# A change to a kernel

A Trainium2 kernel in raw Bass. Each change is traced through the code before it is run; then its result is given, and at the end why.

## The inputs

From the reference program:

~~~python
kernel_name = 'mk_prb_d2_jaxref_r8_8ee8a2'
~~~

The reference program's inputs, by name, type and shape:

~~~text
L0_attn_x: float32 [4, 1024, 128]
L0_attn_Wq: float32 [128, 128]
L0_attn_Wk: float32 [128, 128]
L0_attn_Wv: float32 [128, 128]
L0_attn_Wo: float32 [128, 128]
L0_ffn_gate_w: float32 [128, 8]
L0_ffn_gate_b: float32 [8]
L0_ffn_w1: float32 [8, 128, 256]
L0_ffn_b1: float32 [8, 256]
L0_ffn_w2: float32 [8, 128, 256]
L0_ffn_b2: float32 [8, 256]
L0_ffn_wg: float32 [8, 256, 256]
L0_ffn_bg: float32 [8, 256]
L0_ffn_w3: float32 [8, 256, 128]
L0_ffn_b3: float32 [8, 128]
L1_attn_Wq: float32 [128, 128]
L1_attn_Wk: float32 [128, 128]
L1_attn_Wv: float32 [128, 128]
L1_attn_Wo: float32 [128, 128]
L1_ffn_ln_g: float32 [128]
L1_ffn_ln_b: float32 [128]
L1_ffn_abel_w: float32 [128, 128]
L1_ffn_abel_b: float32 [128]
L1_ffn_gate_w_moe: float32 [128, 8]
L1_ffn_gate_b_moe: float32 [8]
L1_ffn_w1: float32 [8, 128, 512]
L1_ffn_b1: float32 [8, 512]
L1_ffn_w2: float32 [8, 512, 128]
L1_ffn_b2: float32 [8, 128]
L1_ffn_gens: float32 [3, 128, 128]
L1_ffn_mix_w: float32 [256, 1]
L1_ffn_mix_b: float32 [1]
~~~

## The kernel

This version passes the check below. Parts that the changes do not touch are left out, as marked.

~~~python
from contextlib import ExitStack, contextmanager
import concourse.bass as bass
from concourse import mybir
F32 = mybir.dt.float32
BF16 = mybir.dt.bfloat16
F32R = mybir.dt.float32r
U32 = mybir.dt.uint32
ALU = mybir.AluOpType
ACT = mybir.ActivationFunctionType
AX = mybir.AxisListType
P = 128
NEG = -1.0e30
EPS = 1e-5
TILE = 512
SQUARINGS = 7
DEGREE = 8
class Count:
    def __init__(self, eng, sem, start=0):
        self.eng, self.sem, self.start, self.n = eng, sem, start, 0
    def mark(self, ins):
        self.n += 1
        ins.then_inc(self.sem, 1)
    def settle(self):
        self.eng.wait_ge(self.sem, self.start + self.n)
# ... lines 25 to 60 left out
def two_layers(nc, x, a0_wq, a0_wk, a0_wv, a0_wo, f0_gw, f0_gb, f0_w1, f0_b1, f0_w2, f0_b2, f0_wg, f0_bg,
               f0_w3, f0_b3, a1_wq, a1_wk, a1_wv, a1_wo, ln_g, ln_b, abel_w, abel_b, f1_gw, f1_gb,
               f1_w1, f1_b1, f1_w2, f1_b2, gens, mix_w, mix_b, out):
    BATCH, T, D = x.shape
    N_EXP, _, F0 = f0_w1.shape
# ... lines 66 to 68 left out
    GH = 4
    GROUPS = HEADS // GH
    N = BATCH * T
    NBLK, BLK = N // P, T // P
    NTILE = N // TILE
    QT = TILE // P
# ... lines 75 to 79 left out
    TILES = (2 * N + N_EXP * (TILE - 1)) // TILE
# ... lines 81 to 83 left out
    with ctx:
        sb = lambda name, shape, dt, c=ctx: c.enter_context(nc.sbuf_tensor(name, shape, dt))
        sem = lambda name, c=None: nc.alloc_semaphore(name=name)
        ps = ctx.enter_context(nc.psum_tensor("ps", [P, 8, TILE], F32))
        X = sb("X", [P, NBLK, D], F32)
        XN = sb("XN", [P, NBLK, D], F32)
        ATT = sb("ATT", [P, NBLK, D], F32)
# ... lines 91 to 99 left out
        before = sb("before", [P, P], F32)
# ... lines 101 to 109 left out
        FF0, FF1 = F0 // P, F1 // P
# ... lines 111 to 122 left out
        x_in = sem("x_in")
        zeroed = sem("zeroed")
        x_blocks = x.rearrange("b (j p) d -> b p j d", p=P)
        ROW_PARTS = 3 * HD * HEADS * T
# ... lines 127 to 138 left out
        def steps(eng, count, step):
# ... lines 140 to 146 left out
        def pipeline(eng, count, ahead=None, now=None, behind=None, first=None, last=None):
            def step(s, slot, has_last, has_next):
                for work, at, there in ((first, s + 1, has_next), (behind, s - 1, has_last),
                                        (ahead, s + 1, has_next), (now, s, True), (last, s + 1, has_next)):
                    if work and there:
                        work(at, slot if work is now else 1 - slot)
            for work in (first, ahead, last):
                if work:
                    work(0, 0)
            steps(eng, count, step)
            if behind:
                behind(count - 1, (count - 1) % 2)
        with phase() as c:
            vec_rows = sb("vec_rows", [NVEC, P], F32, c)
            A = sb("A", [P, 2, NROT, D], F32, c)
            small_in, pool_steps, gens_in, pe_round, dve_round = (
                sem(n, c) for n in ("small_in", "pool_steps", "gens_in", "pe_round", "dve_round"))
# ... lines 164 to 177 left out
            def _(sp):
                for b in range(BATCH):
                    sp.dma_start(X[:, b * BLK:(b + 1) * BLK, :], x_blocks[b]).then_inc(x_in, 16)
                for dst, src in small[0::2]:
                    sp.dma_start(dst, src).then_inc(small_in, 16)
                sp.wait_ge(small_in, 16 * len(small))
                sp.wait_ge(x_in, 16 * BATCH)
            @block.scalar
            def _(act):
                act.dma_start(E[:, 0], gens.rearrange("g p d -> p g d")).then_inc(gens_in, 16)
                for dst, src in small[1::2]:
                    act.dma_start(dst, src).then_inc(small_in, 16)
# ... lines 190 to 217 left out
            def _(pe):
                pe.wait_ge(pool_steps, POOL_READY)
                pe.wait_ge(dve_round, 1)
                for i in range(NROT):
                    m = pe.transpose(ps[:, 0, i * D:(i + 1) * D], A[:, 0, i, :], ident[:])
                m.then_inc(pe_round, 1)
                for k in range(DEGREE - 1):
                    pe.wait_ge(dve_round, 2 + k)
                    for i in range(NROT):
                        m = pe.matmul(ps[:, 0, i * D:(i + 1) * D], A[:, 1, i, :], E[:, 0, i, :],
                                      start=True, stop=True)
                    m.then_inc(pe_round, 1)
                pe.wait_ge(dve_round, DEGREE + 1)
                for i in range(NROT):
                    m = pe.transpose(ps[:, 1, i * D:(i + 1) * D], E[:, 0, i, :], ident[:])
                m.then_inc(pe_round, 1)
                pe.wait_ge(small_in, 16 * len(small))
                pe.transpose(ps[:, 2, 0:NVEC], vec_rows[:], ident[0:NVEC, 0:NVEC]).then_inc(pe_round, 1)
# ... lines 236 to 265 left out
        with phase() as c:
# ... lines 267 to 270 left out
            parts = sb("parts", [P, 2, 3, 2, TILE], BF16, c)
# ... lines 272 to 276 left out
            parts_stored, v_stored, rows_kept = ([sem(f"{n}{i}", c) for i in range(2)]
                                                 for n in ("parts_stored", "v_stored", "rows_kept"))
            (dve_steps, stats_written, moments_ready, dev_ready, xn_ready, turned, xnt_out, qk_ready, qk_out, v_ready,
             v_out, g_ready, g_out, rest_ready, middle_ready, parts_ready, vpad_set) = (sem(n, c) for n in (
# ... lines 281 to 286 left out
            def _(sp):
# ... lines 288 to 290 left out
                def store(t, slot):
# ... lines 292 to 295 left out
                    for qk in range(2):
                        dst = parts_of(qk, (t - slot) * (ROW_PARTS // 2))
                        for part in range(3):
                            sp.dma_start(dst[part, :, :, slot * TILE:(slot + 1) * TILE].rearrange("d h t -> h d t"),
                                         parts[:, slot, part, qk, :]).then_inc(parts_stored[slot], 16)
# ... lines 301 to 310 left out
            def _(pool):
                pool.memset(vpad[:], 0.0).then_inc(vpad_set, 1)
                pool.wait_ge(vpad_set, 1)
                pool.memset(vpad[:, :, :, :, HD:HD + 1], 1.0).then_inc(vpad_set, 1)
            @block.tensor
            def _(pe):
                def turn(t, slot):
                    pe.wait_ge(xn_ready, t + 1)
                    pe.wait_ge(xnt_out, t + 1)
                    for j in range(QT):
                        m = pe.transpose(ps[:, 0, j * P:(j + 1) * P], xn[:, slot, j, :], ident[:])
                    m.then_inc(turned, 1)
                def products(t, slot):
                    pe.wait_ge(xnt_out, t + 2)
                    for qk, w in enumerate((W["wq0"], W["wk0"])):
                        pe.wait_ge(qk_out, t * 2 + qk + 1)
                        pe.matmul(ps[:, 2 + qk, :], w[:], xnt[:, slot], start=True, stop=True).then_inc(qk_ready, 1)
                    for bank, w, width, ready, out_of in ((4, gw[0], N_EXP, g_ready, g_out),
                                                          (1, W["wv0"], D, v_ready, v_out)):
                        pe.wait_ge(out_of, t + 1)
                        for j in range(QT):
                            m = pe.matmul(ps[:, bank, j * width:(j + 1) * width], xnt[:, slot, j * P:(j + 1) * P],
                                          w[:], start=True, stop=True)
                        m.then_inc(ready, 1)
                pipeline(pe, NTILE, now=products, last=turn)
            @block.scalar
            def _(act):
# ... lines 338 to 340 left out
                def take_rows(t, slot):
                    act.wait_ge(turned, t + 1)
                    act.activation(xnt[:, slot], ps[:, 0, :], ACT.Copy).then_inc(xnt_out, 1)
# ... lines 344 to 356 left out
                def middle_part(t, slot):
                    act.wait_ge(rest_ready, t + 1)
                    act.activation(parts[:, slot, 1], rest[:, slot], ACT.Copy).then_inc(middle_ready, 1)
# ... lines 360 to 364 left out
            def _(dve):
# ... lines 366 to 375 left out
                def take_rest(t, slot):
                    dve.wait_ge(qk_out, t * 2 + 4)
                    dve.tensor_tensor(rest[:, slot], qkf[:, slot], parts[:, slot, 0], ALU.subtract).then_inc(rest_ready, 1)
                    dve.wait_ge(g_ready, t + 1)
                    dve.tensor_tensor(
                        logits[:, tile_blocks(t), :], ps[:, 4, 0:QT * N_EXP].rearrange("p (j e) -> p j e", j=QT),
                        gb[0][:].unsqueeze(1).to_broadcast([P, QT, N_EXP]), ALU.add).then_inc(g_out, 1)
# ... lines 383 to 388 left out
        def squarings(first, end):
            pairs = [ps[:, 1 + k, 0:NROT * D] for k in range(2)]
            def multiply(pe, k, e_ready, e_out):
                if k > first:
                    pe.wait_ge(e_out, k - first)
                if k < SQUARINGS:
                    for out, a, b in ((pairs[0], 1, 0), (pairs[1], 0, 1)):
                        for i in range(NROT):
                            dst = out[:, i * D:(i + 1) * D]
# ... lines 398 to 406 left out
            def take(act, k, e_ready, e_out):
                act.wait_ge(e_ready, k - first + 1)
# ... lines 409 to 418 left out
        def route(layer, rounds, multiply, take, sync=None, gpsimd=None):
            with phase() as c:
# ... lines 421 to 430 left out
                dve_steps, gap_ready, exp_ready, member_ready, counted = (
                    sem(f"{n}{layer}", c) for n in ("dve_steps_r", "gap_ready", "exp_ready", "member_ready",
                                                    "counted"))
                e_ready, e_out = sem(f"e_ready{layer}", c), sem(f"e_out{layer}", c)
# ... lines 435 to 442 left out
                def _(act):
                    for k in rounds:
                        if k - rounds[0] == EARLY:
                            act.wait_ge(gap_ready, 1)
                            act.activation(rank[:], rank[:], ACT.Exp).then_inc(exp_ready, 1)
                        take(act, k, e_ready, e_out)
                @block.tensor
                def _(pe):
                    for k in rounds:
                        if k - rounds[0] == EARLY:
                            pe.wait_ge(member_ready, 1)
                            rows = member[:].rearrange("p n e -> p (n e)")
                            pe.matmul(ps[:, 0, 0:CELLS], before[:], rows, start=True, stop=True)
                            pe.matmul(ps[:, 0, CELLS:2 * CELLS], ones[:], rows, start=True, stop=True)\
                                .then_inc(counted, 1)
                        multiply(pe, k, e_ready, e_out)
                @block.vector
                def _(dve):
# ... lines 461 to 470 left out
                    dve.tensor_tensor(member[:], hot[:, 0], hot[:, 1], ALU.add).then_inc(member_ready, 1)
# ... lines 472 to 501 left out
        def clear_slots(pool, layer):
            pool.dma_start(x_slots[layer].rearrange("(p r) d -> p r d", p=P),
                           zeros[:].unsqueeze(1).to_broadcast([P, TILES * TILE // P, D])).then_inc(zeroed, 16)
        def scatter_rows(pool, layer, scattered):
            pool.wait_ge(zeroed, 16 * (layer + 1))
            for k in range(2):
                for n in range(NBLK):
                    pool.indirect_dma_start(
                        x_slots[layer], bass.IndirectOffsetOnAxis(ap=slot_of[:, k, n:n + 1], axis=0),
                        XN[:, n, :], None, bounds_check=TILES * TILE - 1).then_inc(scattered, 16)
        def gather_rows(pool, layer, dst, gathered, picked):
            per = 2 * TILE // P
            for t in range(NTILE + 1):
                if t < NTILE:
                    for k in range(2):
                        for n in range(t * TILE // P, (t + 1) * TILE // P):
                            pool.indirect_dma_start(
                                dst[:, k, n, :], None, y_slots[layer],
                                bass.IndirectOffsetOnAxis(ap=slot_of[:, k, n:n + 1], axis=0),
                                bounds_check=TILES * TILE - 1).then_inc(gathered[t % 2], 16)
# ... lines 522 to 524 left out
        with phase() as c:
# ... lines 526 to 537 left out
            unit_in = [sem(f"unit_in{g}", c) for g in range(GROUPS)]
            rows_set, rows_steps = sem("rows_set", c), sem("rows_steps", c)
# ... lines 540 to 565 left out
            (rows_clear, score_ready, exp_done, max_ready, bank_free, pv_done, o_out, o_turned,
             shift_ready, shift_turned, shift_out, shift_in, dve_steps) = (
                sem(n, c) for n in (
# ... lines 569 to 571 left out
            rows_used, scattered = sem("rows_used", c), sem("scattered", c)
# ... lines 573 to 577 left out
            STEPS = [(qt, kb) for qt in range(2) for kb in range(4 * (qt + 1))]
            NS = len(STEPS)
            LAST_RETURN_STEP, RETURN_STEP, SHIFT_STEP = 1, 5, 7
            work = [4 - max(0, kb - 4 * qt) for qt, kb in STEPS]
# ... lines 582 to 609 left out
            def _(sp):
                def store_shift(b, g):
                    sp.wait_ge(shift_out, b * GROUPS + g + 1)
                    sp.dma_start(qs[g][96:99].rearrange("r h t -> r (h t)"), shift_t[:]).then_inc(shift_in, 16)
                store_shift(0, 0)
                with sp.Fori(0, BATCH - 1) as b:
                    for g in range(GROUPS):
                        store_shift(*after(b, g, 1))
                        sp.wait_ge(pv_done, b * (GROUPS * NS) + (g + 1) * NS + 2)
                        load(sp, b + 1, g)
                for g in range(GROUPS - 1):
                    store_shift(BATCH - 1, g + 1)
                sp.wait_ge(shift_in, 16 * NU)
            @block.gpsimd
            def _(pool):
                pool.sem_inc(rows_clear, GROUPS)
                clear_slots(pool, 0)
                scatter_rows(pool, 0, scattered)
                clear_slots(pool, 1)
                with pool.Fori(0, BATCH - 1) as b:
                    for g in range(GROUPS):
                        pool.wait_ge(pv_done, b * (GROUPS * NS) + (g + 1) * NS + 2)
                        pool.sem_inc(rows_used, 1)
                        pool.memset(qs[g][96:99].bitcast(U32), 0).then_inc(rows_clear, 1)
                pool.wait_ge(scattered, 16 * 2 * NBLK)
            @block.tensor
            def _(pe):
                def loaded(b, g):
                    pe.wait_ge(unit_in[g], b * UNIT_LOADS + UNIT_LOADS)
                    pe.wait_ge(rows_clear, b * GROUPS + g + 1)
                def first_pass(uses, b, g, lo, hi):
                    for i in range(lo, hi):
# ... lines 642 to 645 left out
                        dst = ps[:, bank, :]
# ... lines 647 to 664 left out
                def scores(b, g, s, pair):
# ... lines 666 to 669 left out
                    for i in range(2):
                        h = 2 * pair + i
                        dst = ps[:, 2 + 2 * (k % 2) + i, :]
# ... lines 673 to 675 left out
                        if kb >= 4 * qt:
                            m = pe.matmul(dst[:, 0:P], identb[:], mask_k[:], start=False, stop=True)
# ... lines 678 to 690 left out
                def unit(b, g, has_last=True, has_next=True, has_after=True, missing=0):
# ... lines 692 to 695 left out
                    for s in range(NS):
                        edges = cuts[s]
                        ahead = has_next if s < NS // 2 else has_after
                        bn, gn, off = ahead_of(s, b, g)
                        if s == NS // 2 and ahead:
                            loaded(bn, gn)
                        def first_pass_part(i):
                            if ahead:
# ... lines 704 to 722 left out
                loaded(0, 0)
                first_pass(uses, 0, 0, 0, NC)
                turn_shift(uses, 0, 0)
                loaded(0, 1)
                first_pass(uses, 0, 1, 0, HALFC)
                unit(0, 0, has_last=False)
                with pe.Fori(0, BATCH - 1) as b:
# ... lines 730 to 737 left out
            def _(act):
                def take_output(b, g, qt):
# ... lines 740 to 742 left out
                    act.activation(o_sb[:], ps[:, 6, :], ACT.Copy).then_inc(o_out, 1)
# ... lines 744 to 761 left out
                with act.Fori(0, BATCH - 1) as b:
# ... lines 763 to 768 left out
            def _(dve):
# ... lines 770 to 777 left out
                def take_output(uses, cnt, b, g, qt):
# ... lines 779 to 784 left out
                    dst = ATT[:, bass.ds(blk, 4), g * 32:(g + 1) * 32].rearrange("p q (h d) -> p q h d", h=GH)
                    dve.tensor_tensor(dst, o[:, :, :, 0:HD], sums[:, qt].unsqueeze(3).to_broadcast([P, 4, GH, HD]),
                                      ALU.mult).then_inc(bank_free, 1)
                def make_shift(uses, cnt, b, g):
# ... lines 789 to 792 left out
                    cnt.mark(dve.tensor_scalar(shift[:, 0], m[:, :, 0:BLK], -1.0, None, ALU.mult))
                    cnt.settle()
                    cnt.mark(dve.scalar_tensor_tensor(shift_rest[:], m[:, :, 0:BLK], -1.0, shift[:, 0],
                                                      ALU.mult, ALU.subtract))
# ... lines 797 to 799 left out
                    dve.tensor_tensor(shift[:, 2], shift_rest[:], shift[:, 1], ALU.subtract).then_inc(shift_ready, 1)
                def take_shift(uses, b, g, first=False):
# ... lines 802 to 804 left out
                    if not first:
# ... lines 806 to 835 left out
                take_shift(uses, 0, 0, first=True)
                reduce(uses, 0, 1, 0, HALFC)
                unit(0, 0, has_last=False)
                with dve.Fori(0, BATCH - 1) as b:
# ... lines 840 to 844 left out
        def tile_traffic(sp, layer, loads, used, y_out, y_sb, y_stored, sp_steps):
            early, middle, late = loads
            turns = (TILES - 2) // 2
            def wait(sem, count):
                sp.wait_ge(sem, count)
                sp.sem_inc(sp_steps, 1)
            def load(group, s, slot, wait=lambda: None):
# ... lines 852 to 854 left out
                tensors, loaded = group
                for dst, src in tensors(e, slot, rows):
                    sp.dma_start(dst, src).then_inc(loaded[slot], 16)
# ... lines 858 to 861 left out
            def step(s, slot, has_last=True, more=True):
                if more:
                    load(early, s + 2, slot, lambda: wait(*used[0](s)))
                if has_last:
                    store(s - 1, 1 - slot)
                    if more or s + 1 < TILES:
# ... lines 868 to 874 left out
            step(0, 0, has_last=False)
            with sp.Fori(0, turns) as i:
                for j in (1, 2):
                    step(i * 2 + j, j % 2)
            for s in range(2 * turns + 1, TILES):
                step(s, s % 2, more=False)
            store(TILES - 1, (TILES - 1) % 2)
            for slot in range(2):
                sp.wait_ge(y_stored[slot], 16 * ((TILES + 1 - slot) // 2) + 16)
        def split_matmul(pe, out, a, b, start, stop):
# ... lines 885 to 890 stand in the diff
            w3 = sb("w3", [P, 2, FF0, D], F32, c)
            vec0 = sb("vec0", [P, 2, PER0], F32, c)
# ... lines 893 to 898 stand in the diff
            y = sb("y", [P, 2, QT, D], F32, c)
            rows_in, gate_in, down_in = ([sem(f"{n}{i}_c", c) for i in range(2)]
                                         for n in ("rows_in", "gate_in", "down_in"))
            y_stored = [sem(f"y_stored{i}", c) for i in range(2)]
# ... lines 903 to 909 stand in the diff
                one = lambda ap, e: ap[bass.ds(e, 1)].squeeze(0)
                early = lambda e, slot, rows: (
                    (xs[:, slot], rows), (w12[:, slot, 0], one(f0_w1, e)), (w12[:, slot, 1], one(f0_w2, e)))
                middle = lambda e, slot, rows: (
                    (vec0[:, slot], vecs[:, bass.ds(e * PER0, PER0)]),
                    (wg[:, slot], one(f0_wg, e).rearrange("(f p) g -> p f g", p=P)))
                late = lambda e, slot, rows: (
                    (w3[:, slot], one(f0_w3, e).rearrange("(f p) g -> p f g", p=P)),
                    (b3[:, slot], one(f0_b3, e).partition_broadcast(P)))
# ... lines 919 to 924 stand in the diff
                    pe.wait_ge(rows_in[slot], (s - slot) * 24 + 48)
                    pe.wait_ge(xt_ready, s + 1)
                    for j in range(QT):
# ... lines 928 to 948 stand in the diff
                    pe.wait_ge(silu_ready, s * FF0 + 2 * FF0)
                    pe.wait_ge(y_out, s + 1)
                    for j in range(QT):
                        for f in range(FF0):
                            m = pe.matmul(ps[:, 6, j * P:(j + 1) * P], act_out[:, slot, f, j * P:(j + 1) * P],
                                          w3[:, slot, f, :], start=(f == 0), stop=(f == FF0 - 1))
                    m.then_inc(y_ready, 1)
                pipeline(pe, TILES, up, gated, behind=down, first=turn)
            @block.scalar
# ... lines 958 to 964 stand in the diff
                        act.wait_ge(x12_ready, s * FF0 + f + 1)
                        act.activation(x1[:, slot, f, :], ps[:, f, :], ACT.Identity, bias=vec0[:, slot, f:f + 1])\
                            .then_inc(x1_ready, 1)
                def silu(s, slot):
                    for go in range(FF0):
                        act.wait_ge(g_ready, s * FF0 + go + 1)
                        act.activation(act_out[:, slot, go, :], ps[:, 4 + go, :], ACT.Silu,
                                       bias=vec0[:, slot, 2 * FF0 + go:2 * FF0 + go + 1]).then_inc(silu_ready, 1)
                act.sem_inc(xt_ready, 1)
                act.sem_inc(silu_ready, FF0)
                pipeline(act, TILES, first, silu, first=take_rows)
            @block.vector
            def _(dve):
# ... lines 978 to 986 stand in the diff
                    dve.tensor_tensor(y[:, slot], ps[:, 6, :].rearrange("p (j d) -> p j d", j=QT),
# ... lines 988 to 994 stand in the diff
        with phase() as c:
            att = sb("att", [P, 2, QT, D], F32, c)
            att_t = sb("att_t", [P, TILE], F32, c)
            x1 = sb("x1b", [P, 2, QT, D], F32, c)
            xn = sb("xnb", [P, 2, QT, D], F32, c)
            xm = sb("xmb", [P, 2, QT, D], F32, c)
            xn_t = sb("xn_t", [P, 2, TILE], F32, c)
            xm_t = sb("xm_t", [P, 2, TILE], F32, c)
            stats = sb("stats1", [P, QT, 6], F32, c)
            moments = sb("moments1", [P, QT, 2], F32, c)
            dev = sb("dev1", [P, QT], F32, c)
            rstd = sb("rstd1", [P, QT], F32, c)
            att_in, xn_kept, xm_kept, rows_kept, gathered = (
                [sem(f"{n}{i}_d", c) for i in range(2)]
                for n in ("att_in", "xn_kept", "xm_kept", "rows_kept", "gathered"))
            (rows_picked, att_turned, att_out, wo_ready, x1_out, sum_steps, norm_steps, stats_written, moments_ready,
             dev_ready, xn_ready, xn_turned, xn_out, xm_ready, xm_turned, xm_out, g_ready, g_out) = (
                sem(f"{n}_d", c) for n in (
# ... lines 1013 to 1015 left out
            sp_steps = sem("sp_steps_d", c)
# ... lines 1017 to 1019 left out
            def _(sp):
                def load(t, slot):
                    sp.dma_start(att[:, slot], ATT[:, tile_blocks(t), :]).then_inc(att_in[slot], 16)
                def keep(t, slot):
# ... lines 1024 to 1028 left out
                    sp.sem_inc(sp_steps, 1)
# ... lines 1030 to 1035 left out
                with sp.Fori(0, NTILE // 2 - 1) as i:
# ... lines 1037 to 1046 left out
            def _(pool):
                gather_rows(pool, 0, picked, gathered, rows_picked)
            @block.tensor
            def _(pe):
# ... lines 1051 to 1076 left out
                pipeline(pe, NTILE, first=attention_out, behind=norms_turned)
            @block.scalar
            def _(act):
                def take_attention(t, slot):
                    act.wait_ge(att_turned, t + 1)
                    act.activation(att_t[:], ps[:, 0, :], ACT.Copy).then_inc(att_out, 1)
# ... lines 1083 to 1086 left out
                def take_norms(t, slot):
                    act.wait_ge(xn_turned, t + 1)
                    act.wait_ge(xn_kept[slot], (t - slot) * 8 + 16)
                    act.activation(xn_t[:, slot], ps[:, 2, :], ACT.Copy).then_inc(xn_out, 1)
# ... lines 1091 to 1097 left out
                pipeline(act, NTILE, first=take_attention, behind=take_norms, now=roots)
            @block.vector
            def _(dve):
                def first_sum(t, slot):
                    cnt = Count(dve, sum_steps, t * SUM_STEPS)
                    dve.wait_ge(wo_ready, t + 1)
                    cnt.mark(dve.tensor_tensor(x1[:, slot], ps[:, 1, :].rearrange("p (j d) -> p j d", j=QT),
                                               X[:, tile_blocks(t), :], ALU.add))
# ... lines 1106 to 1108 left out
                    for k in range(2):
                        for j in range(QT):
                            n = bass.ds(t * QT + j, 1)
                            cnt.mark(dve.scalar_tensor_tensor(
                                x1[:, slot, j, :], picked[:, k, n, :].squeeze(1), share[:, k, n], x1[:, slot, j, :],
                                ALU.mult, ALU.add))
                        cnt.settle()
                def norms(t, slot):
                    cnt = Count(dve, norm_steps, t * NORM_STEPS)
                    moments_of(dve, cnt, lambda j: x1[:, slot, j, :], stats, moments, QT, stats_written)
                    dve.sem_inc(moments_ready, 1)
                    dve.wait_ge(dev_ready, t * 2 + 1)
                    scale_rows(dve, cnt, lambda j: x1[:, slot, j, :], lambda j: xn[:, slot, j, :], moments, dev,
# ... lines 1122 to 1126 left out
                    cnt.mark(dve.tensor_tensor(X[:, tile_blocks(t), :], x1[:, slot], xn[:, slot], ALU.add))
# ... lines 1128 to 1134 left out
                def gate_logits(t, slot):
                    dve.wait_ge(g_ready, t + 1)
                    dve.tensor_tensor(
                        logits[:, tile_blocks(t), :], ps[:, 4, 0:QT * N_EXP].rearrange("p (j e) -> p j e", j=QT),
                        gb[1][:].unsqueeze(1).to_broadcast([P, QT, N_EXP]), ALU.add).then_inc(g_out, 1)
                dve.sem_inc(x1_out, 1)
                dve.sem_inc(g_out, 1)
                pipeline(dve, NTILE, first=first_sum, behind=gate_logits, now=norms)
        route(1, *squarings(4, SQUARINGS + NROT - 1))
        with phase() as c:
# ... lines 1145 to 1155 left out
            (slice_in, t_ready, t_out, dve_steps, qk_ready, qk_out, v_ready, v_out, s_ready, bias_ready, p_ready,
             o_ready, o_out, y_ready, y_out, scattered) = (sem(f"{n}_a", c) for n in (
# ... lines 1158 to 1166 left out
            def _(sp):
                sp.dma_start(xn_b[:], XNT[:, 0:T]).then_inc(slice_in, 16)
                with sp.Fori(0, BATCH - 1) as b:
                    sp.wait_ge(v_ready, b * 2 + 2)
                    sp.dma_start(xn_b[:], XNT[:, bass.ds(b * T + T, T)]).then_inc(slice_in, 16)
            @block.gpsimd
            def _(pool):
                scatter_rows(pool, 1, scattered)
                pool.wait_ge(scattered, 16 * 2 * NBLK)
            @block.tensor
            def _(pe):
                with pe.Fori(0, BATCH) as b:
                    def turn(n, blocks):
# ... lines 1180 to 1198 left out
                    def scores(qb):
# ... lines 1200 to 1203 left out
                        for kt in range(1 + qb // 4):
                            w = min(TILE, n_keys - kt * TILE)
                            last = (kt == qb // 4)
                            m = pe.matmul(ps[:, bank + kt, 0:w], q_t[:, qb * P:(qb + 1) * P],
                                          k_t[:, kt * TILE:kt * TILE + w], start=True, stop=not last)
                            if last:
# ... lines 1210 to 1219 left out
                    for qb in range(BLK):
                        pe.wait_ge(p_ready, b * BLK + qb + 3)
                        for h in range(1 + qb // HALF):
                            turn(T_P[qb] + h, [p_sb[:, qb % 2, kb * P:(kb + 1) * P]
# ... lines 1224 to 1236 left out
            def _(act):
# ... lines 1238 to 1240 left out
                with act.Fori(0, BATCH) as b:
                    for i in range(4):
                        act.wait_ge(qk_ready, b * 4 + i + 1)
                        dst = q_t if i < 2 else k_t
                        act.activation(dst[:, i % 2 * TILE:(i % 2 + 1) * TILE], ps[:, 4 + i, :], ACT.Copy)\
# ... lines 1246 to 1253 left out
                    for qb in range(BLK):
                        if qb + 1 < BLK:
                            exponentials(qb + 1)
                        for h in range(1 + qb // HALF):
# ... lines 1258 to 1260 left out
                            act.activation(p_t[:, qb % 2, h * HALF:h * HALF + n, :],
                                           ps[:, use % 2, 0:n * P].rearrange("p (k q) -> p k q", k=n), ACT.Copy)\
# ... lines 1263 to 1266 left out
                        act.activation(o_t[:], ps[:, 2, 0:P], ACT.Copy).then_inc(o_out, 1)
            @block.vector
            def _(dve):
                dve.sem_inc(y_out, 1)
                with dve.Fori(0, BATCH) as b:
# ... lines 1272 to 1276 left out
                    def maximum(qb):
# ... lines 1278 to 1282 left out
                        dve.tensor_scalar(bias[:, qb:qb + 1], top[:, qb:qb + 1], -SC, None, ALU.mult)\
                            .then_inc(bias_ready, 1)
                    def finish(qb):
                        dve.wait_ge(y_ready, b * BLK + qb + 1)
                        rows = X[:, bass.ds(b * BLK + qb, 1), :].squeeze(1)
                        dve.scalar_tensor_tensor(rows, ps[:, 3, 0:D], rden[:, qb:qb + 1], rows, ALU.mult, ALU.add)\
# ... lines 1289 to 1300 left out
                    assert cnt.n == DVE_STEPS
        with phase() as c:
            u1 = sb("u1", [P, 2, F1], F32, c)
            u2 = sb("u2", [P, 2, FF1, D], F32, c)
            vec1 = sb("vec1", [P, 2, PER1], F32, c)
            b2 = sb("b2", [P, 2, D], F32, c)
            xs = sb("xs1", [P, 2, QT, D], F32, c)
            xt = sb("xt1", [P, 2, TILE], F32, c)
            u1_parts = sb("u1_parts", [P, 2, 2, F1], F32R, c)
            xt_parts = sb("xt_parts1", [P, 2, 2, TILE], F32R, c)
            hid = sb("hid", [P, 2, FF1, TILE], F32, c)
            y = sb("y1", [P, 2, QT, D], F32, c)
            rows_in, vecs_in, down_in, y_stored = ([sem(f"{n}{i}_e", c) for i in range(2)]
                                                   for n in ("rows_in", "vecs_in", "down_in", "y_stored"))
            u1_split, xt_split = sem("u1_split", c), sem("xt_split", c)
            (t_ready, xt_ready, h_ready, gelu_ready, y_ready, y_out) = (
                sem(f"{n}_e", c) for n in ("t_ready", "xt_ready", "h_ready", "gelu_ready", "y_ready", "y_out"))
            sp_steps = sem("sp_steps_e", c)
            block = c.enter_context(nc.Block())
            @block.sync
            def _(sp):
                one = lambda ap, e: ap[bass.ds(e, 1)].squeeze(0)
                early = lambda e, slot, rows: ((xs[:, slot], rows), (u1[:, slot], one(f1_w1, e)))
                middle = lambda e, slot, rows: ((vec1[:, slot], vecs[:, bass.ds(e * PER1 + FIRST1, PER1)]),)
                late = lambda e, slot, rows: (
                    (u2[:, slot], one(f1_w2, e).rearrange("(f p) g -> p f g", p=P)),
                    (b2[:, slot], one(f1_b2, e).partition_broadcast(P)))
                used = (lambda s: (h_ready, s * FF1 + FF1), lambda s: (gelu_ready, s * FF1 + 2 * FF1))
                tile_traffic(sp, 1, ((early, rows_in), (middle, vecs_in), (late, down_in)), used, y_out, y, y_stored,
# ... lines 1330 to 1346 stand in the diff
                    pe.wait_ge(rows_in[slot], (s - slot) * 16 + 32)
                    pe.wait_ge(xt_ready, s + 1)
                    for j in range(QT):
# ... lines 1350 to 1356 stand in the diff
                        split_matmul(pe, ps[:, f, :], u1_parts[:, slot, :, f * P:(f + 1) * P], xt_parts[:, slot],
                                     True, True).then_inc(h_ready, 1)
                def down(s, slot):
                    pe.wait_ge(down_in[slot], (s - slot) * 16 + 32)
                    pe.wait_ge(gelu_ready, s * FF1 + 2 * FF1)
                    pe.wait_ge(y_out, s + 1)
                    for j in range(QT):
                        for f in range(FF1):
# ... lines 1365 to 1371 stand in the diff
                    act.wait_ge(t_ready, s + 1)
                    for dst in (xt[:, slot], xt_parts[:, slot, 0]):
                        m = act.activation(dst, ps[:, 7, :], ACT.Identity, scale=vec("ln_g"), bias=vec("ln_b"))
                    m.then_inc(xt_ready, 1)
                def hidden(s, slot):
                    act.wait_ge(vecs_in[slot], (s - slot) * 8 + 16)
                    for f in range(FF1):
                        act.wait_ge(h_ready, s * FF1 + f + 1)
                        act.activation(hid[:, slot, f, :], ps[:, f, :], ACT.Gelu, bias=vec1[:, slot, f:f + 1])\
                            .then_inc(gelu_ready, 1)
                act.sem_inc(xt_ready, 1)
                act.sem_inc(gelu_ready, FF1)
                pipeline(act, TILES, ahead=hidden, first=take_rows)
            @block.vector
            def _(dve):
                def result(s, slot):
                    dve.wait_ge(y_ready, s + 1)
                    dve.wait_ge(y_stored[slot], (s - slot) * 8 + 16)
                    dve.tensor_tensor(y[:, slot], ps[:, 6, :].rearrange("p (j d) -> p j d", j=QT),
                                      b2[:, slot].unsqueeze(1).to_broadcast([P, QT, D]), ALU.add).then_inc(y_out, 1)
                def split(s, slot):
                    dve.wait_ge(xt_ready, s + 2)
                    dve.tensor_tensor(xt_parts[:, slot, 1], xt[:, slot], xt_parts[:, slot, 0].bitcast(F32), ALU.subtract)\
                        .then_inc(xt_split, 1)
                dve.sem_inc(y_out, 1)
                pipeline(dve, TILES, first=split, now=result)
        with phase() as c:
# ... lines 1399 to 1406 left out
            gathered, stored = ([sem(f"{n}{i}_f", c) for i in range(2)] for n in ("gathered", "stored"))
            (rows_picked, mix_set, a_ready, abel_ready, abel_kept, moe_steps, moe_ready, moe_turned, moe_out, n_ready,
             non_ready, z_ready, g_ready, mix_steps, mixed_ready, t_ready, out_ready) = (sem(f"{n}_f", c) for n in (
                 "rows_picked", "mix_set", "a_ready", "abel_ready", "abel_kept", "moe_steps", "moe_ready",
                 "moe_turned", "moe_out", "n_ready", "non_ready", "z_ready", "g_ready", "mix_steps", "mixed_ready",
# ... lines 1412 to 1416 left out
            def _(sp):
                def store(t, slot):
                    sp.wait_ge(out_ready, t + 3)
                    sp.dma_start(out_rows[:, tile_blocks(t), :], out_sb[:, slot]).then_inc(stored[slot], 16)
                for slot in range(2):
                    sp.sem_inc(stored[slot], 16)
                with sp.Fori(0, NTILE // 2) as i:
                    for slot in range(2):
                        store(i * 2 + slot, slot)
                for slot in range(2):
                    sp.wait_ge(stored[slot], 16 * NTILE // 2 + 16)
            @block.gpsimd
            def _(pool):
                gather_rows(pool, 1, picked, gathered, rows_picked)
            @block.tensor
            def _(pe):
                with pe.Fori(0, NTILE // 2) as i:
# ... lines 1434 to 1440 left out
                def turn(t, slot):
# ... lines 1442 to 1453 left out
                def step(t, slot, has_last, has_next):
# ... lines 1455 to 1463 left out
                    pe.matmul(ps[:, 4 + slot, :], mix[:, 1, :], non[:, slot, :], start=False, stop=True)\
                        .then_inc(z_ready, 1)
                    if has_next:
                        turn(t + 1, 1 - slot)
                turn(0, 0)
                steps(pe, NTILE, step)
                back(NTILE - 1, (NTILE - 1) % 2)
            @block.scalar
            def _(act):
                act.sem_inc(abel_ready, 2)
                act.sem_inc(moe_out, 1)
                act.sem_inc(g_ready, 2)
                with act.Fori(0, NTILE // 2) as i:
                    for slot in range(2):
                        t = i * 2 + slot
                        act.wait_ge(a_ready, t + 1)
                        act.sem_inc(abel_kept, 1)
                        act.activation(abel[:, bass.ds(t * TILE, TILE)], ps[:, slot, :], ACT.Gelu,
                                       bias=vec("abel_b")).then_inc(abel_ready, 1)
                def take_moe(t, slot):
                    act.wait_ge(moe_turned, t + 1)
                    act.activation(moe_t[:, slot], ps[:, 0, :], ACT.Copy).then_inc(moe_out, 1)
                def gate(t, slot):
                    act.wait_ge(z_ready, t + 1)
                    act.activation(g_sb[:, slot], ps[:, 4 + slot, :], ACT.Sigmoid, bias=mixb[:]).then_inc(g_ready, 1)
                pipeline(act, NTILE, now=gate, last=take_moe)
            @block.vector
            def _(dve):
# ... lines 1492 to 1496 left out
                def sum_of_experts(t, slot):
                    cnt = Count(dve, moe_steps, t * MOE_STEPS)
                    dve.wait_ge(rows_picked, t + 1)
                    for k in range(2):
                        for j in range(QT):
                            n = bass.ds(t * QT + j, 1)
                            rows, w = picked[:, k, n, :].squeeze(1), share[:, k, n]
                            if k == 0:
                                cnt.mark(dve.tensor_scalar(moe[:, slot, j, :], rows, w, None, ALU.mult))
                            else:
                                cnt.mark(dve.scalar_tensor_tensor(moe[:, slot, j, :], rows, w, moe[:, slot, j, :],
                                                                  ALU.mult, ALU.add))
                        cnt.settle()
                    dve.sem_inc(moe_ready, 1)
                def output(t, slot):
                    dve.wait_ge(t_ready, t + 1)
                    dve.wait_ge(stored[slot], (t - slot) * 8 + 16)
                    dve.tensor_tensor(out_sb[:, slot], ps[:, 6 + slot, :].rearrange("p (j d) -> p j d", d=D),
                                      X[:, tile_blocks(t), :], ALU.add).then_inc(out_ready, 1)
                def step(t, slot, has_last, has_next):
# ... lines 1517 to 1523 left out
                    cnt.mark(dve.tensor_tensor(mixed[:, slot], non[:, slot], ab, ALU.subtract))
# ... lines 1525 to 1528 left out
                    cnt.mark(dve.tensor_tensor(mixed[:, slot], mixed[:, slot], g_sb[:, slot], ALU.mult))
                    cnt.settle()
                    cnt.mark(dve.tensor_tensor(mixed[:, slot], mixed[:, slot], ab, ALU.add))
# ... lines 1532 to 1534 left out
                steps(dve, NTILE, step)
# ... lines 1536 to 1560 left out
~~~

## The check

Each version is built for the chip and then run in the instruction-level simulator with its race detector on. The run must end, and the outputs must be finite and agree with the reference within bounds. A version can fail by a data race, a semaphore race, a deadlock, NaN or inf, wrong values, a read of memory that it has not written, or a refusal by the build. The simulator fills memory that was never written with NaN and refuses most reads of bytes that still belong to an earlier tile.

## Change 1, to the kernel above

~~~diff
--- before.py
+++ after.py
@@ -885,6 +885,19 @@
             for n, (i, j) in enumerate(((0, 0), (0, 1), (1, 0))):
                 m = pe.matmul(out, a[:, i], b[:, j], start=start and n == 0, stop=stop and n == 2)
             return m
+        def split_weights(pool, s, slot, loaded, count, w, parts, steps):
+            pool.wait_ge(loaded[slot], (s - slot) * (count // 2) + count)
+            pool.sem_inc(steps, 1)
+            pool.tensor_copy(parts[:, slot, 0], w[:, slot]).then_inc(steps, 1)
+            pool.wait_ge(steps, s * 3 + 2)
+            pool.tensor_tensor(parts[:, slot, 1], w[:, slot], parts[:, slot, 0].bitcast(F32), ALU.subtract)\
+                .then_inc(steps, 1)
+        def in_pairs(eng, work):
+            with eng.Fori(0, TILES // 2) as i:
+                for slot in range(2):
+                    work(i * 2 + slot, slot)
+            for s in range(TILES // 2 * 2, TILES):
+                work(s, s % 2)
         with phase() as c:
             w12 = sb("w12", [P, 2, 2, F0], F32, c)
             wg = sb("wg", [P, 2, FF0, F0], F32, c)
@@ -893,6 +906,10 @@
             b3 = sb("b3", [P, 2, D], F32, c)
             xs = sb("xs", [P, 2, QT, D], F32, c)
             xt = sb("xt", [P, 2, TILE], F32, c)
+            w12_parts = sb("w12_parts", [P, 2, 2, 2, F0], F32R, c)
+            wg_parts = sb("wg_parts", [P, 2, 2, FF0, F0], F32R, c)
+            xt_parts = sb("xt_parts", [P, 2, 2, TILE], F32R, c)
+            z_parts = sb("z_parts", [P, 2, 2, FF0, TILE], F32R, c)
             x1 = sb("x1", [P, 2, FF0, TILE], F32, c)
             z = sb("z", [P, 2, FF0, TILE], F32, c)
             act_out = sb("act_out", [P, 2, FF0, TILE], F32, c)
@@ -903,7 +920,8 @@
             (t_ready, xt_ready, x12_ready, x1_ready, z_ready, g_ready, silu_ready, y_ready, y_out) = (
                 sem(f"{n}_c", c) for n in ("t_ready", "xt_ready", "x12_ready", "x1_ready", "z_ready", "g_ready",
                                            "silu_ready", "y_ready", "y_out"))
-            sp_steps = sem("sp_steps_c", c)
+            sp_steps, w12_split, wg_split, xt_split, z_steps = (
+                sem(f"{n}_c", c) for n in ("sp_steps", "w12_split", "wg_split", "xt_split", "z_steps"))
             block = c.enter_context(nc.Block())
             @block.sync
             def _(sp):
@@ -919,6 +937,12 @@
                 used = (lambda s: (x12_ready, s * FF0 + FF0), lambda s: (silu_ready, s * FF0 + 2 * FF0))
                 tile_traffic(sp, 0, ((early, rows_in), (middle, gate_in), (late, down_in)), used, y_out, y, y_stored,
                              sp_steps)
+            @block.gpsimd
+            def _(pool):
+                def split(s, slot):
+                    split_weights(pool, s, slot, rows_in, 48, w12, w12_parts, w12_split)
+                    split_weights(pool, s, slot, gate_in, 32, wg, wg_parts, wg_split)
+                in_pairs(pool, split)
             @block.tensor
             def _(pe):
                 def turn(s, slot):
@@ -928,21 +952,22 @@
                         m = pe.transpose(ps[:, 7, j * P:(j + 1) * P], xs[:, slot, j, :], ident[:])
                     m.then_inc(t_ready, 1)
                 def up(s, slot):
-                    pe.wait_ge(xt_ready, s + 2)
+                    pe.wait_ge(w12_split, s * 3 + 3)
+                    pe.wait_ge(xt_split, s + 1)
                     for f in range(FF0):
                         pe.wait_ge(z_ready, s * FF0 + f + 1)
                         for k in range(2):
-                            m = pe.matmul(ps[:, 2 * k + f, :], w12[:, slot, k, f * P:(f + 1) * P],
-                                          xt[:, slot, :], start=True, stop=True)
+                            m = split_matmul(pe, ps[:, 2 * k + f, :], w12_parts[:, slot, :, k, f * P:(f + 1) * P],
+                                             xt_parts[:, slot], True, True)
                         m.then_inc(x12_ready, 1)
                 def gated(s, slot):
-                    pe.wait_ge(gate_in[slot], (s - slot) * 16 + 32)
+                    pe.wait_ge(wg_split, s * 3 + 3)
                     pe.wait_ge(z_ready, s * FF0 + 2 * FF0)
                     for go in range(FF0):
                         pe.wait_ge(silu_ready, s * FF0 + go + 1)
                         for f in range(FF0):
-                            m = pe.matmul(ps[:, 4 + go, :], wg[:, slot, f, go * P:(go + 1) * P],
-                                          z[:, slot, f, :], start=(f == 0), stop=(f == FF0 - 1))
+                            m = split_matmul(pe, ps[:, 4 + go, :], wg_parts[:, slot, :, f, go * P:(go + 1) * P],
+                                             z_parts[:, slot, :, f], f == 0, f == FF0 - 1)
                         m.then_inc(g_ready, 1)
                 def down(s, slot):
                     pe.wait_ge(down_in[slot], (s - slot) * 16 + 32)
@@ -958,7 +983,9 @@
             def _(act):
                 def take_rows(s, slot):
                     act.wait_ge(t_ready, s + 1)
-                    act.activation(xt[:, slot, :], ps[:, 7, :], ACT.Copy).then_inc(xt_ready, 1)
+                    for dst in (xt[:, slot], xt_parts[:, slot, 0]):
+                        m = act.activation(dst, ps[:, 7, :], ACT.Copy)
+                    m.then_inc(xt_ready, 1)
                 def first(s, slot):
                     act.wait_ge(gate_in[slot], (s - slot) * 16 + 32)
                     for f in range(FF0):
@@ -978,9 +1005,17 @@
                 def product(s, slot):
                     for f in range(FF0):
                         dve.wait_ge(x1_ready, s * FF0 + f + 1)
-                        dve.scalar_tensor_tensor(z[:, slot, f, :], ps[:, 2 + f, :],
-                                                 vec0[:, slot, FF0 + f:FF0 + f + 1], x1[:, slot, f, :],
-                                                 ALU.add, ALU.mult).then_inc(z_ready, 1)
+                        for dst in (z[:, slot, f], z_parts[:, slot, 0, f]):
+                            m = dve.scalar_tensor_tensor(dst, ps[:, 2 + f, :], vec0[:, slot, FF0 + f:FF0 + f + 1],
+                                                         x1[:, slot, f, :], ALU.add, ALU.mult)
+                        m.then_inc(z_steps, 1)
+                        dve.wait_ge(z_steps, s * FF0 + f + 1)
+                        dve.tensor_tensor(z_parts[:, slot, 1, f], z[:, slot, f], z_parts[:, slot, 0, f].bitcast(F32),
+                                          ALU.subtract).then_inc(z_ready, 1)
+                def split(s, slot):
+                    dve.wait_ge(xt_ready, s + 2)
+                    dve.tensor_tensor(xt_parts[:, slot, 1], xt[:, slot], xt_parts[:, slot, 0].bitcast(F32), ALU.subtract)\
+                        .then_inc(xt_split, 1)
                 def result(s, slot):
                     dve.wait_ge(y_ready, s + 1)
                     dve.wait_ge(y_stored[slot], (s - slot) * 8 + 16)
@@ -988,7 +1023,7 @@
                                       b3[:, slot].unsqueeze(1).to_broadcast([P, QT, D]), ALU.add).then_inc(y_out, 1)
                 dve.sem_inc(z_ready, FF0)
                 dve.sem_inc(y_out, 1)
-                pipeline(dve, TILES, ahead=product, behind=result)
+                pipeline(dve, TILES, first=split, ahead=product, behind=result)
         XNT = sb("XNT", [P, N], F32)
         XMT = sb("XMT", [P, N], F32)
         picked = sb("picked", [P, 2, NBLK, D], F32)
@@ -1330,17 +1365,7 @@
                              sp_steps)
             @block.gpsimd
             def _(pool):
-                def split(s, slot):
-                    pool.wait_ge(rows_in[slot], (s - slot) * 16 + 32)
-                    pool.tensor_copy(u1_parts[:, slot, 0], u1[:, slot]).then_inc(u1_split, 1)
-                    pool.wait_ge(u1_split, s * 2 + 1)
-                    pool.tensor_tensor(u1_parts[:, slot, 1], u1[:, slot], u1_parts[:, slot, 0].bitcast(F32), ALU.subtract)\
-                        .then_inc(u1_split, 1)
-                with pool.Fori(0, TILES // 2) as i:
-                    for slot in range(2):
-                        split(i * 2 + slot, slot)
-                for s in range(TILES // 2 * 2, TILES):
-                    split(s, s % 2)
+                in_pairs(pool, lambda s, slot: split_weights(pool, s, slot, rows_in, 32, u1, u1_parts, u1_split))
             @block.tensor
             def _(pe):
                 def turn(s, slot):
@@ -1350,7 +1375,7 @@
                         m = pe.transpose(ps[:, 7, j * P:(j + 1) * P], xs[:, slot, j, :], ident[:])
                     m.then_inc(t_ready, 1)
                 def up(s, slot):
-                    pe.wait_ge(u1_split, s * 2 + 2)
+                    pe.wait_ge(u1_split, s * 3 + 3)
                     pe.wait_ge(xt_split, s + 1)
                     for f in range(FF1):
                         pe.wait_ge(gelu_ready, s * FF1 + f + 1)
@@ -1365,7 +1390,7 @@
                             m = pe.matmul(ps[:, 6, j * P:(j + 1) * P], hid[:, slot, f, j * P:(j + 1) * P],
                                           u2[:, slot, f, :], start=(f == 0), stop=(f == FF1 - 1))
                     m.then_inc(y_ready, 1)
-                pipeline(pe, TILES, up, down, first=turn)
+                pipeline(pe, TILES, first=turn, now=down, last=up)
             @block.scalar
             def _(act):
                 def take_rows(s, slot):
~~~

### Trace

1. Hunks in order.
 - Adds `split_weights` (wait on a load, `pool.sem_inc`, copy, wait, subtract; three counts per tile on `steps`) and `in_pairs` (tile loop on slots 0 and 1).
 - Layer 0 buffers: `w12_parts`, `wg_parts`, `xt_parts`, `z_parts`, F32R.
 - Semaphores `w12_split`, `wg_split`, `xt_split`, `z_steps`.
 - Layer 0 Pool block: splits `w12`, then `wg`, per tile.
 - Layer 0 PE: `up` and `gated` use `split_matmul` on banks `2*k+f` and `4+go`, with new waits.
 - Layer 0 ACT: `take_rows` writes `xt` and `xt_parts[:, slot, 0]`.
 - Layer 0 DVE: `product` writes `z`, both parts of `z_parts`; a new `split` for `xt`; the pipeline gains `first=split`.
 - Layer 1 Pool: the old split, two counts per tile, becomes `split_weights`.
 - Layer 1 PE: waits for `s * 3 + 3`; order becomes turn, down, up.

2. Shapes. Banks `2*k+f` and `4+go` below 6 and 7 give FF0=2, F0=256. `w12_parts[:, slot, 0]` is [P,2,256], as `w12[:, slot]` is. `w12_parts[:, slot, :, k, f*P:(f+1)*P]` is [P,2,P], so `a[:, i]` is [P,P]. `z_parts[:, slot, :, f]` is [P,2,512]; `b[:, j]` is [P,512], one bank. The four buffers add 8+8+8+16 = 40 KiB per partition; the left-out buffers prevent a full total. Pool touches SBUF only, and the new `scalar_tensor_tensor` has one PSUM tensor input.

3. Are accumulation flags right? In `gated`, f=0 gives start on n=0 only; f=1 gives stop on n=2 only. Six matmuls form one group in bank `4+go`. In `up`, each bank holds its own group of three. `start=start and n == 0` opens it and `stop=stop and n == 2` closes it.

4. Load counts. `early` has three tensors, 48 per tile: s=0 waits 0*24+48=48, s=2 waits 2*24+48=96 on slot 0. `middle` has two: 32, then 2*16+32=64. Layer 1 `early` has two: 32, 64. All agree with the DMA increments.

5. Can layer 0 `take_rows(2)` overwrite slot 0 while `up(0)` reads it? It waits `t_ready` for `turn(2)`, which PE issues in step 1, after `up(1)` and `up(0)`. The Trainium skill (TensorE) states that matmuls complete in program order. `up(0)` itself waited `xt_split >= 1`, so the DVE read of `xt` is over too. Two activations precede one increment on the last, and ACT is strict FIFO. Safe.

6. `z` traffic. For s=0, f=0: two writes, `z_steps`=1, `dve.wait_ge(z_steps, 1)`, subtract, `z_ready` from 2 to 3. `gated(0)` waits `z_ready >= 4`, that is both f. For s=3, f=1 the wait is 3*2+2=8, the eighth count. Does `up(1)` touch bank 2 too early? It waits `z_ready >= 3`, whose increment follows the `z_steps` wait after the PSUM readers. Slot reuse: `product(2)` needs `x1_ready` from `first(2)`, hence `up(2)` in PE step 1, issued after `gated(0)` in step 0. Ordered.

7. Deadlock in layer 0? DVE step s runs `split(s+1)`, `result(s-1)`, `product(s+1)`; PE runs `turn(s+1)`, `down(s-1)`, `up(s+1)`, `gated(s)`; ACT runs `take_rows(s+1)`, `first(s+1)`, `silu(s)`. `split(s+1)` needs `take_rows(s+1)` and so `turn(s+1)`, which comes first on PE. `down(s-1)` needs `silu(s-1)`, from ACT's previous step. No cycle in the printed lines; part of the SP step is left out.

8. Layer 1 reorder. PE: `turn(0)`, `up(0)`; step 0: `turn(1)`, `down(0)`, `up(1)`. `down(0)` waits `gelu_ready >= 2*FF1`, from `hidden(0)`, which ACT issues before `take_rows(1)`. `up(1)` then waits on `split(1)`, which DVE issues before `result(0)`. The last `down` has no `up` after it. The reorder holds.

9. The mixed semaphore `steps`. Pool for layer 1, tile 0: wait `rows_in[0] >= 32`, `pool.sem_inc(steps, 1)` gives 1, the copy gives 2, `pool.wait_ge(steps, 2)` passes, and the subtract is issued, to give 3. Tile 1: `pool.wait_ge(loaded[1], 32)`, then `pool.sem_inc(steps, 1)`. Is that increment held until tile 0's subtract is complete? The only line between is the load wait on the other slot. Nothing in `up(0)` must precede that load: `load(early, s + 2, ...)` waits on `used` only for tile 2 onwards, so tile 1's rows need no finished `up`. The wait can pass while the subtract is still running.

10. What the sequencer may do there. The Trainium skill (PSUM, engine versus sequencer instructions) states that semaphore operations run on the sequencer, which waits only for earlier instructions to be dispatched, not completed. So the count can go from 2 to 3 by tile 1's `sem_inc`, with the subtract into `u1_parts[:, 0, 1]` unfinished. PE's `pe.wait_ge(u1_split, s * 3 + 3)` at s=0 asks for 3 and passes on either increment. Middle trip: after copy 3 the count is 11, and either the subtract of tile 3 or the `sem_inc` of tile 4 can make 12, the value `up(3)` wants. For tile 4 the load waits only for `up(2)`, so the ambiguity remains in the loop. The removed code had engine increments only, 2 per tile.

11. Does layer 0 share the fault? After `w12`'s subtract of tile 0, Pool goes through the `wg` copy and `pool.wait_ge(wg_split, 2)` before `w12`'s next `sem_inc`. Each Q7 core takes instructions in order, and an instruction completes when all eight are done, so the `wg` copy's completion implies the earlier subtract's. The `wg` subtract is likewise followed by the wait on `w12_split >= 5` before the next `wg` `sem_inc`. Layer 0 is covered; layer 1, with one split per tile, has no such intervening wait.

12. Does Pool's own wait `s * 3 + 2` suffer? At s=1 it asks for 5: subtract 0, `sem_inc` 1 and copy 1 are all needed. It is sound; only PE's wait is ambiguous.

13. Weighing. Shapes, load counts, accumulation flags and slot reuse hold. The fault is in layer 1: `u1_split` is raised by Pool's sequencer and by Pool's engine work without order, and `up` can be released by the wrong one. The consequence would be a read of `u1_parts[:, slot, 1]` during its write, but the ambiguous wait is met first. The forecast is a semaphore race; the remaining doubt is whether the simulator holds `sem_inc` behind earlier engine work.

Verdict before the run: it fails with a semaphore race (chance of passing: 36 in 100).

### Result

The version failed with a semaphore race.

~~~text
SemaphoreRace: Pool (I-10776) increments semaphore 110:u1_split from 3 to 4 and is not ordered after PE (I-10803)'s wait for it >= 3, which can be met by Pool (I-10774) (incremented it to 3) and also by this update: on hardware the wait may pass after either.
~~~

## Trying a fix

Steps 9 and 10 found it: I-10774 is tile 0's subtract, I-10776 tile 1's `pool.sem_inc`, raising `u1_split` from 3 to 4 beside PE's wait (I-10803). The increment must follow the subtract's completion; a wait in `split_weights` supplies this for all three semaphores.

~~~diff
--- before.py
+++ after.py
@@ -887,4 +887,5 @@
             return m
         def split_weights(pool, s, slot, loaded, count, w, parts, steps):
+            pool.wait_ge(steps, s * 3)
             pool.wait_ge(loaded[slot], (s - slot) * (count // 2) + count)
             pool.sem_inc(steps, 1)
~~~

Tile s begins with all 3*s earlier counts landed, so its `sem_inc` is ordered after every increment PE's wait for 3*s counted. Totals stay at three per tile, and the subtract waited on depends on nothing later, so no deadlock arises; at tile 0 the wait asks for 0. The remaining risk is a fault in layer 1 that the first stop hid, chiefly in the new turn, down, up order, which the printed counts support. Chance of passing: 85 in 100.

The patched version passed the check.

The pass, in the simulator and not on a chip, confirms that the added wait removes the race. It cures the fault, since the subtract's count lands before the next `sem_inc`. It gives up the overlap of layer 1's next copy with the subtract; in layer 0 the wait adds nothing, as step 11's order covers it. Dropping the `sem_inc` and keeping engine increments alone, two per tile as in the code that the change removed from layer 1, would also serve.

## Why change 1 failed

The deciding rule is the checker's: an update that could also meet a wait must be ordered after that wait, or after the increments that the wait counted. The Trainium skill's PSUM page gives the hardware ground of step 10. Before the change `u1_split` had engine increments only, two per tile, in Pool's own order.

A chip could be harmed (not run): `up(0)` could read `u1_parts[:, 0, 1]` while the subtract still writes it.

The trace in hindsight. The forecast was right. Step 9 decided it, with step 10 supplying the sequencer rule.

Step 13's doubt whether the simulator holds the `sem_inc` back is settled as far as the check goes: the subtract counted first in this run, and the checker still objected, because the order was not enforced. Step 11's cover for layer 0 agrees with the report and with the pass, but the patched version adds the wait there too, so its pass alone does not prove it. Step 8's new order in layer 1 ran clean in the patched version. Step 9's early load of tile 1 rests partly on left-out prologue lines, and step 7 on a left-out part of the SP step.

To carry over. When a `sem_inc` is added to a semaphore that engine instructions also raise, check for each waited value whether the next `sem_inc` can be issued before the last engine increment completes; a wait on an unrelated load between them does not order the two.
